# Patched-series transformer with windowed attention, full attention and two expert layers

A Trainium2 kernel in raw Bass, and a series of changes to it. Each change is traced through the code, then its result is given.

The kernel turns four images into 1024 tokens each and passes them, block by block, through windowed attention, gated experts, full attention, a batch norm and a routed feed-forward layer. Within a block every engine runs its own instruction stream, and counted semaphores order the streams. In `full` the loop runs over `ALLT` = 32 tiles of 128 queries: the tensor engine forms scores, the vector engine takes the negated row maximum, the scalar engine exponentiates into `p1`, and the tensor engine transposes the result so that it can be multiplied with `v1`. `p1` and `pT1` have two slots each, chosen by the tile's parity, and PSUM banks 0 to 3 alternate for the scores. The semaphores that hand a tile from one engine to the next rise by one per tile, so a wait for `i + 1` on one of them means that its step of tile `i` is finished.

## The inputs

The reference program's inputs, by name, type and shape:

~~~text
x: float32 [4, 64, 128, 64]
L0_tok_W: float32 [64, 1152]
L0_attn_wq: float32 [1024, 64]
L0_attn_wkv: float32 [128, 64]
L0_attn_wo: float32 [64, 1024]
L0_attn_q_norm_w: float32 [64]
L0_attn_k_norm_w: float32 [64]
L0_ffn_router_w: float32 [8, 64]
L0_ffn_w1: float32 [8, 64, 64]
L0_ffn_b1: float32 [8, 64]
L0_ffn_w2: float32 [8, 64, 64]
L0_ffn_b2: float32 [8, 64]
L1_attn_Wq: float32 [64, 64]
L1_attn_bq: float32 [64]
L1_attn_Wk: float32 [64, 64]
L1_attn_bk: float32 [64]
L1_attn_Wv: float32 [64, 64]
L1_attn_bv: float32 [64]
L1_attn_Wl: float32 [64, 64]
L1_attn_bl: float32 [64]
L1_attn_gamma: float32 [64]
L1_attn_beta: float32 [64]
L1_ffn_gate_w: float32 [64, 8]
L1_ffn_gate_b: float32 [8]
L1_ffn_w1: float32 [8, 64, 256]
L1_ffn_b1: float32 [8, 256]
L1_ffn_w2: float32 [8, 256, 64]
L1_ffn_b2: float32 [8, 64]
~~~

## The kernel

This version passes the check below. Parts that the changes do not touch are left out, as marked.

~~~python
from contextlib import ExitStack
import numpy as np
import concourse.bass as bass
from concourse import mybir
F32 = mybir.dt.float32
BF16 = mybir.dt.bfloat16
I32 = mybir.dt.int32
U32 = mybir.dt.uint32
ALU = mybir.AluOpType
ACT = mybir.ActivationFunctionType
X = mybir.AxisListType.X
P = 128
IMAGES, CH, T, V = 4, 64, 128, 64
D = 64
PATCH, STRIDE = 16, 8
NPATCH = T // STRIDE
SEQ = V * NPATCH
TILES = SEQ // P
ALLT = IMAGES * TILES
FREQ = PATCH // 2 + 1
HEADS = 16
PAIRS = HEADS // 2
WINDOW = 128
CHUNK = 32
CHUNKS = SEQ // CHUNK
SPAN = WINDOW + CHUNK
EARLY = WINDOW // CHUNK
NQ = 4
E = 8
F1 = 256
FCH = E * F1 // P
GROUP_TILES = 4
GROUPS = ALLT // GROUP_TILES
GT = GROUP_TILES * P
CAPACITY = -(-5 * IMAGES * SEQ // (4 * E))
LN_EPS = 1e-5
BN_EPS = 1e-5
RMS_EPS = 1.1920929e-07
HUGE = 3.4028235e38
HALF = 512
Q_COLS, K_COLS, MOE_COLS, Q1_COLS = 0, 2 * PAIRS * P, 2 * (PAIRS + 1) * P, 2 * (PAIRS + 1) * P + E * D
K1_COLS = Q1_COLS + P
PROJ = K1_COLS + P
FFN_COLS = FCH * P + E
SLOT_TILES = E * CAPACITY // P
HALF_TILES = SLOT_TILES // 2
SLOT_ROWS = CAPACITY // SLOT_TILES
CHUNKS_X = HALF_TILES // 4
PER_EXPERT = CAPACITY // P
class Chain:
    def __init__(self, engine, sem):
        self.engine, self.sem, self.n = engine, sem, 0
    def step(self, ins):
        self.n += 1
        ins.then_inc(self.sem, 1)
        self.engine.wait_ge(self.sem, self.n)
def program(nc, inp, out, sent_rows, answered_rows):
    with ExitStack() as ctx:
        def sb(name, shape, dt=F32):
            return ctx.enter_context(nc.sbuf_tensor(name, shape, dt))
        def sem(name):
            return ctx.enter_context(nc.semaphore(name))
        ps = ctx.enter_context(nc.psum_tensor("ps", [P, 8, HALF], F32))
# ... lines 64 to 159 left out
        S = sems
        late = [k for k in loaded if k not in early and k not in ("tok_w", "dft")]
        LATER = 16 * (len(late) + 5)
# ... lines 163 to 166 left out
        def bc(ap, n):
            return ap.unsqueeze(2).to_broadcast([ap.shape[0], ap.shape[1], n])
        def rows(ap, n):
            return ap.unsqueeze(1).to_broadcast([ap.shape[0], n, ap.shape[1]])
# ... lines 171 to 191 left out
        def split_bias(v, ch, b, parts, high, low, rest):
# ... lines 193 to 198 left out
            ch.step(v.scalar_tensor_tensor(out=parts, in0=high, scalar=part_of[:, 0:1], in1=rest, op0=ALU.mult,
                                           op1=ALU.add))
        def half_rows(w):
            return slice(D * w, D * w + D)
        def both_products(banks, cols):
# ... lines 204 to 207 left out
        def both_banks(first):
            return ps[:, first:first + 2, :].rearrange("p a n -> p (a n)")
        def turn_normed(pe, at):
            pe.wait_ge(S["xn_ready"], 1)
            for j in range(TILES // 2):
                ins = nc.tensor.transpose(bank[at + j // 2][:, P * (j % 2):P * (j % 2) + P], xn[:, j].rearrange("p w d -> p (w d)"), ident[:])
                if j % 2:
                    ins.then_inc(S["xT_psum"], 1)
        def turned_scalar(a, at):
            a.wait_ge(S["xT_psum"], 1)
            nc.scalar.activation(xT[:, 0:HALF // 2], bank[at][:, 0:HALF // 2], ACT.Copy)
        def turned_vector(v, at):
            v.wait_ge(S["xT_psum"], 2)
            v.tensor_copy(xT[:, HALF // 2:], bank[at + 1][:, 0:HALF // 2])
        def setup(block):
# ... lines 223 to 286 left out
            def _(pe):
                pe.wait_ge(S["tok_loaded"], 32)
                w = sbuf["tok_w"]
                for o in range(D):
                    for j in range(2):
                        ins = nc.tensor.matmul(bank[0][D * j:D * j + D, o * STRIDE:(o + 1) * STRIDE], w[:, o, :],
                                               sbuf["dft"][:, j * STRIDE:(j + 1) * STRIDE], start=True, stop=True)
                ins.then_inc(S["tok_done"], 1)
                pe.wait_ge(S["h_ready"], 1)
                nc.tensor.matmul(bank[1][:, 0:D], bvrep[:], sbuf["wl1"][:], start=True, stop=True)
                for r in range(2):
                    ins = nc.tensor.matmul(bank[1][half_rows(r), D:2 * D], sbuf["wvT1"][:], sbuf["wl1"][:], start=True,
                                           stop=True)
                ins.then_inc(S["proj_done"], 1)
                pe.wait_ge(S["xn_ready"], 1)
                pe.wait_ge(S["x_loaded"], 16)
                for r in range(STRIDE):
                    ins = token_products(r)
                ins.then_inc(S["prod_done"], 1)
            @block.scalar
            def _(a):
                load_x(nc.scalar, 0, S["x_loaded"])
                a.wait_ge(S["prod_done"], 1)
                nc.scalar.activation(tokensT, bank[5][:], ACT.Copy)
        def load_x(sp, b, s):
            sp.dma_start(xb[:], inp["x"][bass.ds(b, 1)].rearrange("b p r s -> (b p) r s")).then_inc(s, 16)
        def token_products(r):
            for w in range(2):
                ins = nc.tensor.matmul(bank[5][D * w:D * w + D, :], weff[:, r, :], xb[:, r, w * HALF:(w + 1) * HALF],
                                       start=(r == 0), stop=(r == STRIDE - 1))
            return ins
        def turn_halves(src, done):
            for j in range(TILES // 2):
                ins = nc.tensor.transpose(bank[3][:, P * j:P * j + P], src[:, P * j:P * j + P], ident[:])
            ins.then_inc(done, 1)
        def tokens(block):
            @block.tensor
            def _(pe):
                turn_halves(tokensT, S["tok_done"])
                turn_normed(pe, 1)
            @block.scalar
            def _(a):
                a.wait_ge(S["tok_done"], 1)
                nc.scalar.activation(h[:].rearrange("p (w j) d -> p j w d", w=2),
                                     bank[3][:].rearrange("p (j w d) -> p j w d", w=2, d=D), ACT.Copy).then_inc(S["h_ready"], 1)
                turned_scalar(a, 1)
            @block.vector
            def _(v):
                ch = Chain(v, S["dve_chain"])
                v.wait_ge(S["h_ready"], 1)
                layernorm(v, ch, h[:], xn_in_order, tmp, moe, st, TILES)
                turned_vector(v, 1)
        PAIR_ORDER = (PAIRS, *range(PAIRS))
        UNITS = 2 * len(PAIR_ORDER)
        K_SUMS, K_VALUES, K_NORMS = 3, 4, 6
        Q_SUMS = (12, 20)
        ROPE = (sbuf["rope_cos"], sbuf["rope_sin"])
        def project(block):
            @block.tensor
            def _(pe):
                def k_sums():
                    pe.wait_ge(S["square_done"], 1)
                    for i in range(TILES):
                        ins = nc.tensor.matmul(bank[7][:, i:i + 1], k_squares[:, P * i:P * i + P],
                                               sbuf["by_head"][:, 0:1], start=True, stop=True)
                    ins.then_inc(S["v_psum"], 1)
                def token_values():
                    pe.wait_ge(S["v_dve"], 1)
                    for j in range(TILES // 2):
                        for w in range(2):
                            ins = nc.tensor.matmul(bank[6 + w][:, D * j:D * j + D], xT[half_rows(w), P * j:P * j + P],
                                                   sbuf["wv0"][half_rows(w), :], start=True, stop=True)
                    ins.then_inc(S["v_psum"], 1)
                def k_norms():
                    pe.wait_ge(S["v_act"], 1)
                    pe.wait_ge(S["k_root"], 1)
                    for w in range(2):
                        ins = nc.tensor.matmul(bank[6 + w][:], ones[:], diag[:, w * HALF:(w + 1) * HALF], start=True,
                                               stop=True)
                    ins.then_inc(S["v_psum"], 1)
# ... lines 367 to 396 left out
            def _(a):
                for u, pair in enumerate(PAIR_ORDER):
                    a.wait_ge(S["prod_done"], 2 * u + 1)
                    src = both_banks(2 * (2 * u % 3))
                    if pair < PAIRS:
                        nc.scalar.activation(sq[:, :, pair, :], src.rearrange("p (c t) -> p c t", t=CHUNK),
                                             ACT.Square).then_inc(S["square_done"], 1)
                    else:
                        nc.scalar.activation(k_squares, src, ACT.Square).then_inc(S["square_done"], 1)
                    if 2 * u == K_VALUES:
                        a.wait_ge(S["v_psum"], 2)
                        nc.scalar.activation(values.rearrange("p (w n) d -> p w (n d)", w=2), ps[:, 6:8, 0:HALF // 2],
                                             ACT.Copy).then_inc(S["v_act"], 1)
            @block.sync
            def _(sp):
                n = 0
                sp.wait_ge(S["v_act"], 1)
                sp.wait_ge(S["set_ready"], 1)
                for s in range(NQ):
                    low = CHUNK * s
                    sp.dma_start(vwin[0:P - low, NQ + s::NQ, :], values[low:P, 0:TILES - 1, :]).then_inc(S["x_loaded"], 16)
                    n += 1
                    if s:
                        sp.dma_start(vwin[P - low:P, s::NQ, :], values[0:low, :, :]).then_inc(S["x_loaded"], 16)
                        n += 1
                for s in range(NQ):
                    for q in range(NQ):
                        sp.dma_start(vrem[CHUNK * q:CHUNK * q + CHUNK, s::NQ, :],
                                     values[CHUNK * s:CHUNK * s + CHUNK, :, :]).then_inc(S["x_loaded"], 16)
                        n += 1
                sp.wait_ge(S["x_loaded"], 16 * n)
            @block.vector
            def _(v):
# ... lines 430 to 439 left out
                for s in range(UNITS):
                    u, c = divmod(s, 2)
                    v.wait_ge(S["proj_done"], s + 1)
                    if u >= 2:
                        v.wait_ge(S["rot_done"], u - 1)
                    v.tensor_tensor(prod[:, u % 2, c, :], both_banks(2 * (s % 3)), ROPE[c][:],
                                    ALU.mult).then_inc(S["prod_done"], 1)
                    if s == K_SUMS:
                        v.wait_ge(S["v_psum"], 1)
                        ch.step(v.tensor_scalar(rk[:], bank[7][:, 0:TILES], D * RMS_EPS, None, ALU.add))
                        v.sem_inc(S["v_dve"], 1)
                        one_over_root(v, ch, rk[:], rk[:])
                        v.tensor_tensor(diag[:].rearrange("p (i k) -> p i k", k=P), rows(ident[:], TILES), bc(rk[:], P),
                                        ALU.mult).then_inc(S["k_root"], 1)
                    if s == K_NORMS:
                        v.wait_ge(S["v_psum"], 3)
                        v.scalar_tensor_tensor(out=kT[:, WINDOW:], in0=k_turned, scalar=wqk[:, 0:1], in1=both_banks(6),
                                               op0=ALU.mult, op1=ALU.mult).then_inc(S["v_dve"], 1)
                    if s == Q_SUMS[0]:
                        q_sums(0)
                q_sums(1)
                one_over_root(v, ch, rqflat, rqflat)
            @block.gpsimd
            def _(g):
                g.memset(vwin[:, 0:NQ, :], 0.0).then_inc(S["set_ready"], 1)
                for u, pair in enumerate(PAIR_ORDER):
                    g.wait_ge(S["prod_done"], 2 * u + 2)
                    dst, first, second = k_turned, prod[:, u % 2, 0, :], prod[:, u % 2, 1, :]
                    if pair < PAIRS:
                        dst = qT[:, :, pair, :]
                        first, second = (z.rearrange("p (c t) -> p c t", t=CHUNK) for z in (first, second))
                    g.tensor_tensor(dst, first, second, ALU.add).then_inc(S["rot_done"], 1)
        def windowed(block, b):
            @block.sync
            def _(sp):
                load_x(sp, b + 1, S["x_loaded"])
                sp.wait_ge(S["x_loaded"], 16)
            def s_banks(c):
                return slice(2 * (c % 2), 2 * (c % 2) + 2)
            def row_max(c):
                return ps[:, s_banks(c), HALF - 2:HALF]
            @block.tensor
            def _(pe):
# ... lines 483 to 503 left out
                def turn(c):
                    pe.wait_ge(S["scaled"], c + 1)
                    if c >= 1:
                        pe.wait_ge(S["pT_ready"], c)
                    for q in range(NQ + 1):
                        for r in range(2):
# ... lines 510 to 512 left out
                def values(c):
                    pe.wait_ge(S["pT_ready"], c + 1)
                    if c >= 1:
                        pe.wait_ge(S["oT_ready"], c)
                    for own_keys in range(2):
                        for hh in range(2):
                            for e in range(2):
# ... lines 520 to 525 left out
                                else:
                                    nc.tensor.matmul(o, vwin[:, c, :], pT[:, c % 2, P * q:P * q + P], start=True,
                                                     stop=True, skip_group_check=True)
                    ins.then_inc(S["pv_done"], 1)
                for n in range(CHUNKS + 4):
                    if n < CHUNKS:
# ... lines 532 to 534 left out
                    if n >= 4:
                        values(n - 4)
                pe.wait_ge(S["oT_ready"], CHUNKS)
                for p in range(PAIRS):
                    for w in range(2):
# ... lines 540 to 550 left out
            def _(v):
                ch = Chain(v, S["dve_chain"])
                for n in range(CHUNKS + 3):
# ... lines 554 to 563 left out
                    if c >= 0:
                        v.wait_ge(S["transposed"], c + 1)
                        if c >= 2:
                            v.wait_ge(S["pv_done"], c - 1)
                        v.tensor_copy(pT[:, c % 2, :].rearrange("p (q r t) -> p r q t", r=2, t=D),
                                      ps[:, 4:6, 0:(NQ + 1) * D].rearrange("p r (q t) -> p r q t", t=D)).then_inc(
                                          S["pT_ready"], 1)
                    c = n - 1
                    if 0 <= c < CHUNKS:
                        v.wait_ge(S["exp_done"], NQ * (c + 1))
                        v.reciprocal(small[:, c % 4, 3, :], small[:, c % 4, 2, :]).then_inc(S["sums_inverted"], 1)
                v.wait_ge(S["wo_done"], 1)
                v.tensor_tensor(res[:, bass.ds(b * TILES, TILES), :].rearrange("p (w j) d -> p j w d", w=2),
                                h[:].rearrange("p (w j) d -> p j w d", w=2),
                                bank[3][:].rearrange("p (j w d) -> p j w d", w=2, d=D), ALU.add)
            @block.gpsimd
            def _(g):
                for c in range(CHUNKS):
                    g.wait_ge(S["sums_inverted"], c + 1)
                    if c >= 2:
                        g.wait_ge(S["transposed"], c - 1)
                    g.tensor_tensor(probs[:, c % 3, :, 0:P], probs[:, c % 3, :, 0:P], bc(small[:, c % 4, 3, :], P),
                                    ALU.mult)
                    g.tensor_tensor(own[:, c % 2, :].rearrange("p (q k) -> p q k", q=NQ), probs[:, c % 3, :, P:SPAN],
                                    bc(small[:, c % 4, 3, :], CHUNK), ALU.mult).then_inc(S["scaled"], 1)
            @block.scalar
            def _(a):
                def outputs(c):
                    a.wait_ge(S["pv_done"], c + 1)
                    nc.scalar.activation(oT[:, :, CHUNK * c:CHUNK * (c + 1)].rearrange("p (h a) t -> p h a t", h=2),
                                         ps[:, 6:8, 0:P].rearrange("p h (a t) -> p h a t", t=CHUNK),
                                         ACT.Copy).then_inc(S["oT_ready"], 1)
                for c in range(CHUNKS):
                    a.wait_ge(S["bias_ready"], c + 1)
                    if c >= 3:
                        a.wait_ge(S["transposed"], c - 2)
                    for q in range(NQ):
                        if q == 2 and c >= 4:
                            outputs(c - 4)
                        e, hh = divmod(q, 2)
                        nc.scalar.activation(probs[:, c % 3, q, :],
                                             bank[2 * (c % 2) + e][:, SPAN * hh:SPAN * hh + SPAN], ACT.Exp,
                                             bias=small[:, c % 4, 1, q:q + 1], scale=rq[:, c, e, hh:hh + 1],
                                             accum_out=small[:, c % 4, 2, q:q + 1]).then_inc(S["exp_done"], 1)
                for c in range(CHUNKS - 4, CHUNKS):
                    outputs(c)
                a.wait_ge(S["proj_done"], 1)
                nc.scalar.activation(outT, bank[0][:], ACT.Copy).then_inc(S["v_act"], 1)
                a.wait_ge(S["tok_done"], 1)
                nc.scalar.activation(tokensT, bank[5][:], ACT.Copy)
# ... lines 614 to 635 left out
        def normalize(v, ch):
            for at in of_round:
                ch.step(v.tensor_reduce(sn[0][:, at], res[:, at, :], X, ALU.add))
                ch.step(v.tensor_scalar(sn[1][:, at], sn[0][:, at], 1.0 / D, None, ALU.mult))
                v.tensor_tensor(hl[:, at, :], res[:, at, :], bc(sn[1][:, at], D), ALU.subtract).then_inc(S["high_done"], 1)
            for k, at in enumerate(of_round):
                v.wait_ge(S["rest_done"], k + 1)
# ... lines 643 to 646 left out
            for b in range(IMAGES):
                at = tiles_of(b)
                v.tensor_tensor(normed_in_order[:, b], hl[:, at, :].rearrange("p (w j) d -> p w j d", w=2),
                                bc(sn[4][:, at], D).rearrange("p (w j) d -> p w j d", w=2),
                                ALU.mult).then_inc(S["xn_ready"], 1)
        def add_normed(g):
# ... lines 653 to 656 left out
        def squares_of(a):
            for k, at in enumerate(of_round):
                a.wait_ge(S["high_done"], k + 1)
                nc.scalar.activation(squared[:, at, :], hl[:, at, :], ACT.Square).then_inc(S["rest_done"], 1)
        def turn_image(pe, b, at):
            pe.wait_ge(S["xn_ready"], b + 1)
            for j in range(TILES // 2):
                ins = nc.tensor.transpose(bank[at][:, P * j:P * j + P], normed_pairs[:, b, j], ident[:])
            ins.then_inc(S["xT_psum"], 1)
        def keep_turned(a, b, at):
            a.wait_ge(S["xT_psum"], b + 1)
            nc.scalar.activation(turned_all[:, b], bank[at][:], ACT.Copy).then_inc(S["xT_act"], 1)
        def image_products(banks, cols, b):
            for w in range(2):
                ins = nc.tensor.matmul(bank[banks + w][:], proj_w[half_rows(w), cols], turned_all[half_rows(w), b],
                                       start=True, stop=True)
            return ins
        def experts(block):
            comb = lg[7]
            @block.tensor
            def _(pe):
                for b in range(IMAGES):
                    turn_image(pe, b, b)
                for b in range(IMAGES):
                    pe.wait_ge(S["xT_act"], b + 1)
                    for j in range(TILES // 2):
                        for w in range(2):
                            col = E * (TILES // 2 * b + j)
                            ins = nc.tensor.matmul(bank[6 + w][:, col:col + E], turned_all[half_rows(w), b, P * j:P * j + P],
                                                   sbuf["router"][half_rows(w), :], start=True, stop=True)
                ins.then_inc(S["tok_done"], 1)
                def hidden(n):
                    b, k = divmod(n, E // 2)
                    if n >= 2:
                        pe.wait_ge(S["exp_done"], n - 2 + 2)
                    image_products(2 * (n % 2), slice(MOE_COLS + P * k, MOE_COLS + P * k + P), b).then_inc(S["proj_done"], 1)
                def outputs(i):
# ... lines 694 to 698 left out
                    if i >= 2:
                        pe.wait_ge(S["prod_done"], i - 1)
                    at = 4 + 2 * (i % 2)
                    for r in range(2):
                        nc.tensor.matmul(bank[at + r][:, 0:HALF // 2], part_rows[half_rows(r)],
                                         moe_b2[half_rows(r)].rearrange("p (k r d) -> p r k d", r=2, d=D)[:, r],
                                         start=True, stop=True, skip_group_check=True)
                    for k in range(E // 2):
                        for r in range(2):
                            ins = nc.tensor.matmul(bank[at + r][:, D * k:D * k + D],
                                                   hT[half_rows(r), b % 2, k, P * t:P * t + P], moe_w2[half_rows(r), k, :],
                                                   start=False, stop=True, skip_group_check=True)
                    ins.then_inc(S["pv_done"], 1)
                for n in range(2 * (E // 2)):
                    hidden(n)
# ... lines 714 to 719 left out
            def _(a):
                squares_of(a)
                for b in range(IMAGES):
                    keep_turned(a, b, b)
                a.wait_ge(S["h_ready"], 1)
                nc.scalar.activation(lg[1], lg[0], ACT.Exp).then_inc(S["exp_done"], 1)
                for n in range(IMAGES * (E // 2)):
                    b, k = divmod(n, E // 2)
                    a.wait_ge(S["proj_done"], n + 1)
                    if b >= 2 and k == 0:
                        a.wait_ge(S["pv_done"], TILES * (b - 1))
                    nc.scalar.activation(hT[:, b % 2, k], both_banks(2 * (n % 2)), ACT.Gelu,
                                         bias=sbuf["moe_b1"][:, k:k + 1]).then_inc(S["exp_done"], 1)
            @block.vector
            def _(v):
# ... lines 735 to 765 left out
                for i in range(ALLT):
                    b, t = divmod(i, TILES)
                    w, j = divmod(t, TILES // 2)
                    v.wait_ge(S["pv_done"], i + 1)
                    if i >= 4:
                        v.wait_ge(S["scaled"], i - 3)
                    at = 4 + 2 * (i % 2)
                    gate = comb[:, ALLT // 2 * w + TILES // 2 * b + j, :].rearrange("p (k r) -> p r k", r=2)
                    v.tensor_tensor(yw[:, i % 4].rearrange("p (r k) d -> p r k d", r=2),
                                    ps[:, at:at + 2, 0:HALF // 2].rearrange("p r (k d) -> p r k d", d=D),
                                    gate.unsqueeze(3).to_broadcast([P, 2, E // 2, D]),
                                    ALU.mult).then_inc(S["prod_done"], 1)
# ... lines 778 to 781 left out
            def _(g):
                ch = Chain(g, S["pool_chain"])
                add_normed(g)
                for i in range(ALLT):
                    g.wait_ge(S["prod_done"], i + 1)
                    if i % 2:
                        g.tensor_tensor(quarters_sum[:, :, i // 2, :], yw[:, i % 4, 0:4, :], yw[:, i % 4, 4:8, :],
                                        ALU.add).then_inc(S["scaled"], 1)
                    else:
                        ch.step(g.tensor_tensor(yw[:, i % 4, 0:4, :], yw[:, i % 4, 0:4, :], yw[:, i % 4, 4:8, :], ALU.add))
                        g.tensor_tensor(halves_sum[:, :, i // 2, :], yw[:, i % 4, 0:2, :], yw[:, i % 4, 2:4, :],
                                        ALU.add).then_inc(S["scaled"], 1)
        qT1 = big1_flat[:, 2 * ALLT * D:4 * ALLT * D].rearrange("p (b n) -> p b n", b=IMAGES)
        kT1 = xflat[:, 0:4 * SEQ].rearrange("p (b n) -> p b n", b=IMAGES)
        v1 = xflat[:, 4 * SEQ:6 * SEQ].rearrange("p (i d) -> p i d", d=D)
        p1 = big2[:, 0:2, :]
        pT1 = big2[:, 2:4, :]
        def full(block):
            @block.tensor
            def _(pe):
                def projections(b):
                    pe.wait_ge(S["xT_act"], b + 1)
                    if b:
                        pe.wait_ge(S["h_ready"], b)
                        pe.wait_ge(S["square_done"], b)
                        pe.wait_ge(S["v_act"], b)
                    for n, first in enumerate((Q1_COLS, K1_COLS)):
                        image_products(2 * n, slice(first, first + P), b).then_inc(S["proj_done"], 1)
                    for j in range(TILES // 2):
                        for w in range(2):
                            ins = nc.tensor.matmul(bank[4 + w][:, D * j:D * j + D],
                                                   turned_all[half_rows(w), b, P * j:P * j + P],
                                                   wvl[half_rows(w), :], start=True, stop=True)
                    ins.then_inc(S["proj_done"], 1)
                turn_image(pe, 0, 6)
                turn_image(pe, 1, 7)
                for b in range(IMAGES):
                    projections(b)
                    if b + 2 < IMAGES:
                        turn_image(pe, b + 2, 6 + b)
                def scores(i):
                    if i == 0:
                        pe.wait_ge(S["h_ready"], IMAGES)
                        pe.wait_ge(S["square_done"], IMAGES)
                    if i >= 2:
                        pe.wait_ge(S["exp_done"], i - 1)
                    b, t = divmod(i, TILES)
                    for w in range(2):
                        ins = nc.tensor.matmul(bank[2 * (i % 2) + w][:], qT1[half_rows(w), b, P * t:P * t + P],
                                               kT1[half_rows(w), b, w * HALF:(w + 1) * HALF], start=True, stop=True)
                    ins.then_inc(S["scores_done"], 1)
                def turn(i):
                    pe.wait_ge(S["exp_done"], i + 1)
                    if i == 0:
                        pe.wait_ge(S["v_act"], IMAGES)
                    else:
                        pe.wait_ge(S["pT_ready"], i)
                    for k in range(8):
                        for r in range(2):
                            ins = nc.tensor.transpose(bank[4 + r][:, D * k:D * k + D],
                                                      p1[half_rows(r), i % 2, P * k:P * k + P],
                                                      ident[half_rows(r), half_rows(r)])
                    ins.then_inc(S["transposed"], 1)
                def values(i):
                    pe.wait_ge(S["pT_ready"], i + 1)
                    if i >= 1:
                        pe.wait_ge(S["last"], i)
                    for k in range(8):
                        for r in range(2):
                            ins = nc.tensor.matmul(bank[6 + r][:, 0:D], pT1[half_rows(r), i % 2, P * k:P * k + P],
                                                   v1[half_rows(r), TILES * (i // TILES) + k, :], start=(k == 0),
                                                   stop=(k == 7))
                    ins.then_inc(S["pv_done"], 1)
                for n in range(ALLT + 2):
                    if n < ALLT:
                        scores(n)
                    if 1 <= n < ALLT + 1:
                        turn(n - 1)
                    if n >= 2:
                        values(n - 2)
            @block.scalar
            def _(a):
                squares_of(a)
                keep_turned(a, 0, 6)
                keep_turned(a, 1, 7)
                for b in range(IMAGES):
                    a.wait_ge(S["proj_done"], 3 * b + 1)
                    nc.scalar.activation(qT1[:, b], both_banks(0), ACT.Identity, bias=bq[:, 0:1],
                                         scale=1.0 / D).then_inc(S["h_ready"], 1)
                    a.wait_ge(S["proj_done"], 3 * b + 3)
                    nc.scalar.activation(v1[:, tiles_of(b), :].rearrange("p (w j) d -> p w (j d)", w=2),
                                         ps[:, 4:6, 0:HALF // 2], ACT.Copy).then_inc(S["v_act"], 1)
                    if b + 2 < IMAGES:
                        keep_turned(a, b + 2, 6 + b)
                for n in range(ALLT + 1):
                    if n < ALLT:
                        a.wait_ge(S["bias_ready"], n + 1)
                        if n >= 2:
                            a.wait_ge(S["transposed"], n - 1)
                        nc.scalar.activation(p1[:, n % 2, :], both_banks(2 * (n % 2)), ACT.Exp, bias=sn[1][:, n:n + 1],
                                             accum_out=sn[2][:, n:n + 1]).then_inc(S["exp_done"], 1)
                    i = n - 1
                    if i >= 0:
                        a.wait_ge(S["transposed"], i + 1)
                        if i >= 2:
                            a.wait_ge(S["pv_done"], i - 1)
                        nc.scalar.activation(pT1[:, i % 2, :].rearrange("p (k r t) -> p r k t", r=2, t=D),
                                             ps[:, 4:6, :].rearrange("p r (k t) -> p r k t", t=D),
                                             ACT.Copy).then_inc(S["pT_ready"], 1)
            @block.vector
            def _(v):
                ch = Chain(v, S["dve_chain"])
                normalize(v, ch)
                for b in range(IMAGES):
                    v.wait_ge(S["proj_done"], 3 * b + 2)
                    v.tensor_scalar(kT1[:, b], both_banks(2), bk[:, 0:1], None, ALU.add).then_inc(S["square_done"], 1)
                for n in range(ALLT + 2):
                    if n < ALLT:
                        v.wait_ge(S["scores_done"], n + 1)
                        v.tensor_reduce(sn[1][:, n:n + 1], both_banks(2 * (n % 2)), X, ALU.max,
                                        negate=True).then_inc(S["bias_ready"], 1)
                    i = n - 1
                    if 0 <= i < ALLT:
                        v.wait_ge(S["exp_done"], i + 1)
                        ch.step(v.reciprocal(sn[0][:, i:i + 1], sn[2][:, i:i + 1]))
                    i = n - 2
                    if i >= 0:
                        v.wait_ge(S["pv_done"], i + 1)
                        ch.step(v.scalar_tensor_tensor(out=hl[:, i, :], in0=bank[6][:, 0:D], scalar=sn[0][:, i:i + 1],
                                                       in1=vbias[:], op0=ALU.mult, op1=ALU.add))
                        v.scalar_tensor_tensor(out=hl[:, i, :], in0=bank[7][:, 0:D], scalar=sn[0][:, i:i + 1],
                                               in1=hl[:, i, :], op0=ALU.mult, op1=ALU.add).then_inc(S["last"], 1)
            @block.gpsimd
            def _(g):
                add_normed(g)
        big1_tok = big1_flat[:, 0:ALLT * D].rearrange("p (i d) -> p i d", d=D)
        def batchnorm(block):
            @block.sync
            def _(sp):
                for dst, k in ((ffn_w, "ffn_w"), (ffn_w2, "ffn_w2"), (ffn_b1, "ffn_b1"), (spare_rows, "spare_rows")):
                    sp.dma_start(dst, inp[k]).then_inc(S["x_loaded"], 16)
                sp.dma_start(ffn_b2.rearrange("p e d -> p (e d)"),
                             inp["ffn_b2"].to_broadcast([P, E * D])).then_inc(S["x_loaded"], 16)
                for k in range(E):
                    sp.dma_start(sent_rows[CAPACITY * k:CAPACITY * (k + 1), :].rearrange("(p t) d -> p t d", p=P),
                                 zeros[:, 0:D].unsqueeze(1).to_broadcast([P, CAPACITY // P, D])).then_inc(S["zero_done"], 16)
                sp.wait_ge(S["x_loaded"], 16 * 5)
                sp.wait_ge(S["zero_done"], 16 * E)
            q4 = [slice(TILES * g, TILES * g + TILES) for g in range(IMAGES)]
            @block.tensor
            def _(pe):
                for step in range(2):
                    if step:
                        pe.wait_ge(S["square_done"], 1)
                    src = (hl, big1_tok)[step]
                    for g in range(IMAGES):
                        ins = nc.tensor.matmul(bank[step][:], ones_mean[:], src[:, q4[g], :], start=(g == 0),
                                               stop=(g == IMAGES - 1))
                    ins.then_inc(S["proj_done"], 1)
            @block.scalar
            def _(a):
                a.wait_ge(S["h_ready"], 1)
                nc.scalar.activation(big1_tok[:], hl[:], ACT.Square).then_inc(S["square_done"], 1)
            @block.vector
            def _(v):
                ch = Chain(v, S["dve_chain"])
                v.wait_ge(S["proj_done"], 1)
                ch.step(v.tensor_reduce(mean_row[:], bank[0][:].rearrange("p (i d) -> p d i", d=D), X, ALU.add))
                ch.step(v.tensor_tensor(hl[:], hl[:], rows(mean_row[:], ALLT), ALU.subtract))
                v.sem_inc(S["h_ready"], 1)
                v.memset(ten_k[:, 0, :], 1e4)
                v.memset(ten_k[:, 1, :], -1e4)
                v.wait_ge(S["proj_done"], 2)
                ch.step(v.tensor_reduce(var_row[:], bank[1][:].rearrange("p (i d) -> p d i", d=D), X, ALU.add))
                ch.step(v.tensor_scalar(var_row[:], var_row[:], BN_EPS, None, ALU.add))
                one_over_root(v, ch, mean_row[:], var_row[:])
                ch.step(v.tensor_copy(var_row[:], mean_row[:]))
                ch.step(v.tensor_tensor(var_row[:], var_row[:], gammarow[:], ALU.mult))
                ch.step(v.tensor_tensor(hl[:], hl[:], rows(var_row[:], ALLT), ALU.mult))
                ch.step(v.tensor_tensor(hl[:], hl[:], rows(betarow[:], ALLT), ALU.add))
                ch.step(v.scalar_tensor_tensor(out=res[:], in0=hl[:], scalar=0.0, in1=res[:], op0=ALU.max, op1=ALU.add))
        G = GROUP_TILES
# ... lines 964 to 974 left out
        maski = vwin[:].rearrange("p c d -> p (c d)")[:, 2 * G * D:3 * G * D].bitcast(I32)
        y_out = vrem[:].rearrange("p (g i) d -> p g (i d)", i=G)
        sa = [st_all[:, k, :] for k in range(8)]
        PAIR_TILES = ALLT // 2
        COLS = 2 * E
        def in_order(e, f):
            return hid[:, e % 2, f, :].rearrange("p (t a s) -> p a t s", a=2, s=SLOT_ROWS)
        def both(n):
            return ps[:, 2 * (n % 3):2 * (n % 3) + 2, 0:CAPACITY // 2].rearrange("p a (t s) -> p a t s", s=SLOT_ROWS)
        def routed(block):
            @block.tensor
            def _(pe):
                for j in range(PAIR_TILES):
                    if j % 4 == 0:
                        pe.wait_ge(S["xn_ready"], j // 4 + 1)
                    ins = nc.tensor.transpose(bank[j // 4][:, P * (j % 4):P * (j % 4) + P],
                                              xn_all[:, 2 * j:2 * j + 2, :].rearrange("p a d -> p (a d)"), ident[:])
                    if j % 4 == 3:
                        ins.then_inc(S["xT_psum"], 1)
                for j in range(PAIR_TILES):
                    if j % 4 == 0:
                        pe.wait_ge(S["xT_act"], j // 4 + 1)
                    for a in range(2):
                        r = slice(D * a, D * a + D)
                        ins = nc.tensor.matmul(bank[6 + a][:, E * j:E * j + E], xn_turned[r, j, :],
# ... lines 1000 to 1006 left out
                for t in range(HALF_TILES):
                    if t % 4 == 0:
                        pe.wait_ge(S[f"back{t // 4}"], 16)
                    ins = nc.tensor.transpose(bank[t // 4][:, P * (t % 4):P * (t % 4) + P], came[:, t, :], ident[:])
                    if t % 4 == 3:
                        ins.then_inc(S["turned_back"], 1)
# ... lines 1013 to 1041 left out
            def _(a):
                for k in range(PAIR_TILES // 4):
                    a.wait_ge(S["xT_psum"], k + 1)
                    nc.scalar.activation(xn_turned[:, 4 * k:4 * k + 4, :].rearrange("p j n -> p (j n)"), bank[k][:],
                                         ACT.Copy).then_inc(S["xT_act"], 1)
                a.wait_ge(S["h_ready"], 1)
                nc.scalar.activation(la[1], la[0], ACT.Exp).then_inc(S["exp_done"], 1)
                for k in range(0, HALF_TILES // 4, 2):
                    a.wait_ge(S["turned_back"], k + 1)
                    nc.scalar.activation(came_turned[:, 4 * k:4 * k + 4, :].rearrange("p j n -> p (j n)"), bank[k][:],
                                         ACT.Copy).then_inc(S["low_done"], 1)
                for e in range(E):
                    n = 2 * e
                    a.wait_ge(S["proj_done"], n + 1)
                    if e >= 2:
                        a.wait_ge(S["y_psum"], e - 1)
                    nc.scalar.activation(in_order(e, 0), both(n), ACT.Relu,
                                         bias=ffn_b1[:, n:n + 1]).then_inc(S["hid_act"], 1)
            @block.vector
            def _(v):
# ... lines 1062 to 1140 left out
                for gg in range(GROUPS):
# ... lines 1142 to 1152 left out
                    v.tensor_tensor(y_out[:, gg, :], y_finite, res[:, at, :].rearrange("p i d -> p (i d)"),
                                    ALU.add).then_inc(S["last"], 1)
            @block.gpsimd
            def _(g):
                g.wait_ge(S["slots_ready"], 1)
                for i in range(ALLT):
                    g.indirect_dma_start(sent_rows, bass.IndirectOffsetOnAxis(send_to[:, i:i + 1].bitcast(U32), 0),
                                         xn_all[:, i, :], None).then_inc(S["sent"], 16)
                g.wait_ge(S["slots_ready"], 2)
                g.wait_ge(S["stored"], 16 * E)
                for i in range(ALLT):
                    g.indirect_dma_start(fetched[:, i, :], None, answered_rows,
                                         bass.IndirectOffsetOnAxis(fetch_from[:, i:i + 1].bitcast(U32), 0)).then_inc(
                                             S[f"got{i // G}"], 16)
            @block.sync
            def _(sp):
                sp.wait_ge(S["sent"], 16 * ALLT)
                back = sent_rows[0:E * CAPACITY, :].rearrange("(p t h) d -> p t (h d)", h=2, t=HALF_TILES)
                for k in range(CHUNKS_X):
                    sp.dma_start(came[:, 4 * k:4 * k + 4, :], back[:, 4 * k:4 * k + 4, :]).then_inc(S[f"back{k}"], 16)
                store = answered_rows.rearrange("(p e j) d -> p e j d", e=E, j=PER_EXPERT)
                for e in range(E):
                    sp.wait_ge(S["y_ready"], e + 1)
                    sp.dma_start(store[:, e], answers[:, e]).then_inc(S["stored"], 16)
                for gg in range(GROUPS):
                    sp.wait_ge(S["last"], gg + 1)
                    sp.dma_start(out[:, gg * G:gg * G + G, :], y_out[:, gg, :].rearrange(
                        "p (i d) -> p i d", d=D)).then_inc(S["x_loaded"], 16)
                sp.wait_ge(S["x_loaded"], 16 * GROUPS)
# ... lines 1182 to 1190 left out
def constants():
# ... lines 1192 to 1199 left out
    c["rope_cos"] = np.tile(np.cos(theta), (2, 1)).astype(f)
    c["rope_sin"] = np.tile(np.sin(theta) * sign, (2, 1)).astype(f)
    t = np.arange(CHUNK)
    c["row_of_t"] = np.tile(np.eye(CHUNK, dtype=f), (1, NQ))
# ... lines 1204 to 1211 left out
    c["first_weight"] = np.tile(np.arange(E, 0, -1, dtype=f), (P, 1))
    return c
def layouts(i):
    def two(a):
        return np.concatenate([a, a], axis=0)
# ... lines 1217 to 1248 left out
def kernel(**inputs):
# ... lines 1250 to 1253 left out
    for name, a in {**constants(), **layouts(inputs)}.items():
        a = np.ascontiguousarray(a)
        arrays[f"in_{name}"] = a
        args[name] = nc.dram_tensor(f"in_{name}", a.shape, mybir.dt.from_np(a.dtype), kind="ExternalInput").ap()
    out = nc.dram_tensor("out", (IMAGES * SEQ, D), F32, kind="ExternalOutput").ap()
    sent = nc.dram_tensor("sent_rows", (E * CAPACITY + IMAGES * SEQ, D), F32, kind="Internal").ap()
    answered = nc.dram_tensor("answered_rows", (E * CAPACITY, D), F32, kind="Internal").ap()
# ... lines 1261 to 1264 left out
~~~

## The check

Each version is built for the chip and then run in the instruction-level simulator with its race detector on. The run must end, and the outputs must be finite and agree with the reference within bounds. A version can fail by a data race (a PSUM bank conflict among them), a semaphore race, a deadlock, NaN or inf, wrong values, a read of memory that it has not written, or a refusal by the build. The simulator fills memory that was never written with NaN and refuses most reads of bytes that still belong to an earlier tile.

## Change 1, to the kernel above

~~~diff
--- before.py
+++ after.py
@@ -796,6 +796,9 @@
         v1 = xflat[:, 4 * SEQ:6 * SEQ].rearrange("p (i d) -> p i d", d=D)
         p1 = big2[:, 0:2, :]
         pT1 = big2[:, 2:4, :]
+        oT1 = big2[:, 4, 0:2 * P].rearrange("p (a q) -> p a q", a=2)
+        def of_half(turned_tile, r):
+            return turned_tile.rearrange("p (k r t) -> p r k t", r=2, t=D)[:, r]
         def full(block):
             @block.tensor
             def _(pe):
@@ -836,6 +839,7 @@
                         pe.wait_ge(S["v_act"], IMAGES)
                     else:
                         pe.wait_ge(S["pT_ready"], i)
+                        pe.wait_ge(S["pTr_ready"], i)
                     for k in range(8):
                         for r in range(2):
                             ins = nc.tensor.transpose(bank[4 + r][:, D * k:D * k + D],
@@ -844,20 +848,28 @@
                     ins.then_inc(S["transposed"], 1)
                 def values(i):
                     pe.wait_ge(S["pT_ready"], i + 1)
+                    pe.wait_ge(S["pTr_ready"], i + 1)
+                    if i >= 1:
+                        pe.wait_ge(S["oT_ready"], i)
+                    for k in range(8):
+                        ins = nc.tensor.matmul(bank[6][half_rows(k % 2), 0:P], v1[:, TILES * (i // TILES) + k, :],
+                                               pT1[:, i % 2, P * k:P * k + P], start=(k < 2), stop=(k >= 6),
+                                               skip_group_check=True)
+                    ins.then_inc(S["pv_done"], 1)
+                def both_sums(i):
+                    pe.wait_ge(S["oT_ready"], i + 1)
                     if i >= 1:
                         pe.wait_ge(S["last"], i)
-                    for k in range(8):
-                        for r in range(2):
-                            ins = nc.tensor.matmul(bank[6 + r][:, 0:D], pT1[half_rows(r), i % 2, P * k:P * k + P],
-                                                   v1[half_rows(r), TILES * (i // TILES) + k, :], start=(k == 0),
-                                                   stop=(k == 7))
-                    ins.then_inc(S["pv_done"], 1)
-                for n in range(ALLT + 2):
+                    nc.tensor.matmul(bank[7][:, 0:D], oT1[:, i % 2, :], both_halves[:], start=True,
+                                     stop=True).then_inc(S["wo_done"], 1)
+                for n in range(ALLT + 3):
                     if n < ALLT:
                         scores(n)
                     if 1 <= n < ALLT + 1:
                         turn(n - 1)
-                    if n >= 2:
+                    if n >= 3:
+                        both_sums(n - 3)
+                    if 2 <= n < ALLT + 2:
                         values(n - 2)
             @block.scalar
             def _(a):
@@ -873,21 +885,26 @@
                                          ps[:, 4:6, 0:HALF // 2], ACT.Copy).then_inc(S["v_act"], 1)
                     if b + 2 < IMAGES:
                         keep_turned(a, b + 2, 6 + b)
-                for n in range(ALLT + 1):
+                for n in range(ALLT + 3):
+                    i = n - 3
+                    if i >= 0:
+                        a.wait_ge(S["pv_done"], i + 1)
+                        if i >= 2:
+                            a.wait_ge(S["wo_done"], i - 1)
+                        nc.scalar.activation(oT1[:, i % 2, :], bank[6][:, 0:P], ACT.Copy).then_inc(S["oT_ready"], 1)
+                    i = n - 1
+                    if 0 <= i < ALLT:
+                        a.wait_ge(S["transposed"], i + 1)
+                        if i >= 2:
+                            a.wait_ge(S["pv_done"], i - 1)
+                        nc.scalar.activation(of_half(pT1[:, i % 2, :], 0), bank[4].rearrange("p (k t) -> p k t", t=D),
+                                             ACT.Copy).then_inc(S["pT_ready"], 1)
                     if n < ALLT:
                         a.wait_ge(S["bias_ready"], n + 1)
                         if n >= 2:
                             a.wait_ge(S["transposed"], n - 1)
                         nc.scalar.activation(p1[:, n % 2, :], both_banks(2 * (n % 2)), ACT.Exp, bias=sn[1][:, n:n + 1],
                                              accum_out=sn[2][:, n:n + 1]).then_inc(S["exp_done"], 1)
-                    i = n - 1
-                    if i >= 0:
-                        a.wait_ge(S["transposed"], i + 1)
-                        if i >= 2:
-                            a.wait_ge(S["pv_done"], i - 1)
-                        nc.scalar.activation(pT1[:, i % 2, :].rearrange("p (k r t) -> p r k t", r=2, t=D),
-                                             ps[:, 4:6, :].rearrange("p r (k t) -> p r k t", t=D),
-                                             ACT.Copy).then_inc(S["pT_ready"], 1)
             @block.vector
             def _(v):
                 ch = Chain(v, S["dve_chain"])
@@ -895,22 +912,25 @@
                 for b in range(IMAGES):
                     v.wait_ge(S["proj_done"], 3 * b + 2)
                     v.tensor_scalar(kT1[:, b], both_banks(2), bk[:, 0:1], None, ALU.add).then_inc(S["square_done"], 1)
-                for n in range(ALLT + 2):
+                for n in range(ALLT + 3):
                     if n < ALLT:
                         v.wait_ge(S["scores_done"], n + 1)
                         v.tensor_reduce(sn[1][:, n:n + 1], both_banks(2 * (n % 2)), X, ALU.max,
                                         negate=True).then_inc(S["bias_ready"], 1)
                     i = n - 1
                     if 0 <= i < ALLT:
+                        v.wait_ge(S["transposed"], i + 1)
+                        if i >= 2:
+                            v.wait_ge(S["pv_done"], i - 1)
+                        v.tensor_copy(of_half(pT1[:, i % 2, :], 1), bank[5].rearrange("p (k t) -> p k t", t=D)).then_inc(
+                            S["pTr_ready"], 1)
                         v.wait_ge(S["exp_done"], i + 1)
                         ch.step(v.reciprocal(sn[0][:, i:i + 1], sn[2][:, i:i + 1]))
-                    i = n - 2
+                    i = n - 3
                     if i >= 0:
-                        v.wait_ge(S["pv_done"], i + 1)
-                        ch.step(v.scalar_tensor_tensor(out=hl[:, i, :], in0=bank[6][:, 0:D], scalar=sn[0][:, i:i + 1],
-                                                       in1=vbias[:], op0=ALU.mult, op1=ALU.add))
+                        v.wait_ge(S["wo_done"], i + 1)
                         v.scalar_tensor_tensor(out=hl[:, i, :], in0=bank[7][:, 0:D], scalar=sn[0][:, i:i + 1],
-                                               in1=hl[:, i, :], op0=ALU.mult, op1=ALU.add).then_inc(S["last"], 1)
+                                               in1=vbias[:], op0=ALU.mult, op1=ALU.add).then_inc(S["last"], 1)
             @block.gpsimd
             def _(g):
                 add_normed(g)
~~~

The change has `values` in `full` form transposed outputs in `bank[6]`, keeps them in `oT1`, sums both halves by `both_sums`, and splits the copy into `pT1` between the scalar and vector engines. Two things are to be checked: whether the reordered waits on `pT_ready`, `pTr_ready`, `oT_ready`, `wo_done` and `last` form no cycle, and whether each buffer and bank is read before its next overwrite.

In pass `n` the work can be listed in one line: `scores(n)`, the scalar copy of `bank[6]`, `turn(n - 1)`, the vector's maximum, the two copies into `pT1`, the vector's reciprocal, the exponential, `both_sums(n - 3)`, `values(n - 2)`, the vector's last statement. This keeps each engine's own program order. `turn(n - 1)` needs `exp_done`, `pT_ready` and `pTr_ready` from pass `n - 1`; `both_sums(n - 3)` needs `oT_ready` from this pass and `last` from the pass before. Every wait points backwards in the list or to an earlier pass, so no circle exists.

Both copies into `pT1` wait for `pv_done` at `i - 1`, so `values(i - 2)` has read the slot, and their columns are disjoint. `oT1` waits for `wo_done` at `i - 1`. Tile `i` rewrites banks 4, 5, 6 and 7 only after `pT_ready`, `pTr_ready`, `oT_ready` and `last` reach `i`. In `bank[6]` the starts at `k` 0 and 1 lie on partitions 0-63 and 64-127; the Trainium skill's PSUM page limits a start's clearing to the quadrants written. `p1` and banks 0 to 3 keep their waits on `transposed` and `exp_done`, so every tile is read before its overwrite.

Verdict: it passes the check.

Result: the version passed the check.

## Change 2, on top of change 1

This one passes the check and is taken as given; a later change starts from it.

~~~diff
--- before.py
+++ after.py
@@ -33,6 +33,7 @@
 GROUPS = ALLT // GROUP_TILES
 GT = GROUP_TILES * P
 CAPACITY = -(-5 * IMAGES * SEQ // (4 * E))
+IDLE_PRODUCTS = 11
 LN_EPS = 1e-5
 BN_EPS = 1e-5
 RMS_EPS = 1.1920929e-07
@@ -338,7 +339,7 @@
                 turned_vector(v, 1)
         PAIR_ORDER = (PAIRS, *range(PAIRS))
         UNITS = 2 * len(PAIR_ORDER)
-        K_SUMS, K_VALUES, K_NORMS = 3, 4, 6
+        K_SUMS, K_VALUES, K_NORMS, K_SCALED = 3, 4, 8, 9
         Q_SUMS = (12, 20)
         ROPE = (sbuf["rope_cos"], sbuf["rope_sin"])
         def project(block):
@@ -451,7 +452,7 @@
                         one_over_root(v, ch, rk[:], rk[:])
                         v.tensor_tensor(diag[:].rearrange("p (i k) -> p i k", k=P), rows(ident[:], TILES), bc(rk[:], P),
                                         ALU.mult).then_inc(S["k_root"], 1)
-                    if s == K_NORMS:
+                    if s == K_SCALED:
                         v.wait_ge(S["v_psum"], 3)
                         v.scalar_tensor_tensor(out=kT[:, WINDOW:], in0=k_turned, scalar=wqk[:, 0:1], in1=both_banks(6),
                                                op0=ALU.mult, op1=ALU.mult).then_inc(S["v_dve"], 1)
@@ -671,10 +672,14 @@
                 ins = nc.tensor.matmul(bank[banks + w][:], proj_w[half_rows(w), cols], turned_all[half_rows(w), b],
                                        start=True, stop=True)
             return ins
+        def idle_products(at, n=IDLE_PRODUCTS, moved=proj_w[:, 0:HALF]):
+            for _ in range(n):
+                nc.tensor.matmul(bank[at][:], ident[:], moved, start=True, stop=True)
         def experts(block):
             comb = lg[7]
             @block.tensor
             def _(pe):
+                idle_products(7)
                 for b in range(IMAGES):
                     turn_image(pe, b, b)
                 for b in range(IMAGES):
@@ -816,6 +821,7 @@
                                                    turned_all[half_rows(w), b, P * j:P * j + P],
                                                    wvl[half_rows(w), :], start=True, stop=True)
                     ins.then_inc(S["proj_done"], 1)
+                idle_products(5)
                 turn_image(pe, 0, 6)
                 turn_image(pe, 1, 7)
                 for b in range(IMAGES):
@@ -1004,6 +1010,7 @@
         def routed(block):
             @block.tensor
             def _(pe):
+                idle_products(5)
                 for j in range(PAIR_TILES):
                     if j % 4 == 0:
                         pe.wait_ge(S["xn_ready"], j // 4 + 1)
~~~

## Change 3, on top of change 2

~~~diff
--- before.py
+++ after.py
@@ -324,6 +324,7 @@
             @block.tensor
             def _(pe):
                 turn_halves(tokensT, S["tok_done"])
+                idle_products(5, 6, xflat[:, 0:HALF])
                 turn_normed(pe, 1)
             @block.scalar
             def _(a):
@@ -911,6 +912,14 @@
                             a.wait_ge(S["transposed"], n - 1)
                         nc.scalar.activation(p1[:, n % 2, :], both_banks(2 * (n % 2)), ACT.Exp, bias=sn[1][:, n:n + 1],
                                              accum_out=sn[2][:, n:n + 1]).then_inc(S["exp_done"], 1)
+                    i = n - 1
+                    if i >= 0:
+                        a.wait_ge(S["transposed"], i + 1)
+                        if i >= 2:
+                            a.wait_ge(S["pv_done"], i - 1)
+                        nc.scalar.activation(pT1[:, i % 2, :].rearrange("p (k r t) -> p r k t", r=2, t=D),
+                                             ps[:, 4:6, :].rearrange("p r (k t) -> p r k t", t=D),
+                                             ACT.Copy).then_inc(S["pT_ready"], 1)
             @block.vector
             def _(v):
                 ch = Chain(v, S["dve_chain"])
@@ -918,25 +927,22 @@
                 for b in range(IMAGES):
                     v.wait_ge(S["proj_done"], 3 * b + 2)
                     v.tensor_scalar(kT1[:, b], both_banks(2), bk[:, 0:1], None, ALU.add).then_inc(S["square_done"], 1)
-                for n in range(ALLT + 3):
+                for n in range(ALLT + 2):
                     if n < ALLT:
                         v.wait_ge(S["scores_done"], n + 1)
                         v.tensor_reduce(sn[1][:, n:n + 1], both_banks(2 * (n % 2)), X, ALU.max,
                                         negate=True).then_inc(S["bias_ready"], 1)
                     i = n - 1
                     if 0 <= i < ALLT:
-                        v.wait_ge(S["transposed"], i + 1)
-                        if i >= 2:
-                            v.wait_ge(S["pv_done"], i - 1)
-                        v.tensor_copy(of_half(pT1[:, i % 2, :], 1), bank[5].rearrange("p (k t) -> p k t", t=D)).then_inc(
-                            S["pTr_ready"], 1)
                         v.wait_ge(S["exp_done"], i + 1)
                         ch.step(v.reciprocal(sn[0][:, i:i + 1], sn[2][:, i:i + 1]))
-                    i = n - 3
+                    i = n - 2
                     if i >= 0:
-                        v.wait_ge(S["wo_done"], i + 1)
+                        v.wait_ge(S["pv_done"], i + 1)
+                        ch.step(v.scalar_tensor_tensor(out=hl[:, i, :], in0=bank[6][:, 0:D], scalar=sn[0][:, i:i + 1],
+                                                       in1=vbias[:], op0=ALU.mult, op1=ALU.add))
                         v.scalar_tensor_tensor(out=hl[:, i, :], in0=bank[7][:, 0:D], scalar=sn[0][:, i:i + 1],
-                                               in1=vbias[:], op0=ALU.mult, op1=ALU.add).then_inc(S["last"], 1)
+                                               in1=hl[:, i, :], op0=ALU.mult, op1=ALU.add).then_inc(S["last"], 1)
             @block.gpsimd
             def _(g):
                 add_normed(g)
@@ -1010,7 +1016,6 @@
         def routed(block):
             @block.tensor
             def _(pe):
-                idle_products(5)
                 for j in range(PAIR_TILES):
                     if j % 4 == 0:
                         pe.wait_ge(S["xn_ready"], j // 4 + 1)
~~~

The change adds idle matmuls on `xflat` to `tokens`, drops those in `routed`, and in `full` adds a whole-tile scalar copy into `pT1` and rewrites the vector loop without its own copy. Two things are to be checked: whether `pTr_ready` reaches the counts that `turn` and `values` wait for, and whether `transposed` reaches `i + 1` in every pass of the added copy.

`pTr_ready` was raised by the vector's `tensor_copy` out of `bank[5]`, which the diff deletes. `turn(1)`, in tensor pass 2, still waits for it at 1, and `values(0)` does too. The count stays 0, so the tensor engine stops there. `transposed` rises at most 32 times, while the added copy runs to `n` = 34 and asks for 33 at `n` = 33. Both are faults, yet another event comes before either deadlock can be established.

In scalar pass 1 the kept copy writes `of_half(pT1[:, i % 2, :], 0)` for tile 0. The exponential follows; it waits for `bias_ready` at 2, which depends on `scores(1)` and says nothing of that copy. Then the added copy writes all of `pT1[:, 0, :]`, half 0 included, after waiting only for `transposed` at 1, already met. No wait on `pT_ready` stands between the two scalar writes of the same bytes.

Both carry the same `bank[4]` numbers, as `turn(1)` is blocked, so a chip would not be harmed by this overlap and would hang instead. The check meets the unordered write first.

Verdict: it fails with a data race.

Result: the version failed with a data race.

~~~text
RaceCondition: Single-core race (core 0)
WRITE(big2) without proper synchronization with prior op WRITE(big2) which is Activation instruction #737, but this WRITE is only synchronized with Activation instructions through #736.
Prior Instruction I-4635 : ACT Activation wait:S[transposed]>=1 out=[dt.float32@big2_set+2048:[[8192, 128], [128, 8], [1, 64]]] in=[dt.float32@ps_set+2048:[[4096, 128], [1, 512]], 0, 1, 0] func=ActivationFunctionType.Copy  update:S[pT_ready]++1
Current Instruction I-4639 : ACT Activation wait:S[transposed]>=1 out=[dt.float32@big2_set+2048:[[8192, 128], [64, 2], [128, 8], [1, 64]]] in=[dt.float32@ps_set+2048:[[4096, 128], [1, 1024]], 0, 1, 0] func=ActivationFunctionType.Copy  update:S[pT_ready]++1
~~~

## Change 4, on top of change 1

~~~diff
--- before.py
+++ after.py
@@ -839,7 +839,6 @@
                         pe.wait_ge(S["v_act"], IMAGES)
                     else:
                         pe.wait_ge(S["pT_ready"], i)
-                        pe.wait_ge(S["pTr_ready"], i)
                     for k in range(8):
                         for r in range(2):
                             ins = nc.tensor.transpose(bank[4 + r][:, D * k:D * k + D],
~~~

The change removes the wait on `pTr_ready` from `turn` in `full`, leaving the waits on `exp_done` and `pT_ready`. Two things are to be checked: whether the remaining waits ensure that the vector engine has copied the previous tile out of `bank[5]` before `turn` overwrites it, and whether `values` still waits for both halves of `pT1` before reading them.

`turn(i)` transposes into `bank[4]` and `bank[5]`. The scalar engine empties `bank[4]` and raises `pT_ready`; the vector engine empties `bank[5]` with the `tensor_copy` that raises `pTr_ready`. Take `turn(1)` in tensor pass 2. It waits for `exp_done` at 2 and `pT_ready` at 1. The second exponential waits for `bias_ready` at 2, raised by the vector's `tensor_reduce` of pass 1, and the copy of tile 0 out of `bank[5]` comes after that reduction. `pT_ready` speaks only for the scalar engine. `values(0)` does wait for `pTr_ready` at 1, but it is issued after `turn(1)` in the same pass.

Nothing therefore holds the transposes of tile 1 off `bank[5]` while the vector engine reads tile 0. The Trainium skill's PSUM page calls a tensor write against a vector read of one bank and quadrant a collision, and the bytes themselves are overwritten.

`values(i)` still waits for `pT_ready` and `pTr_ready` at `i + 1`, so its reads of `pT1` follow both writes. The source of half 1 is what is left unprotected.

Verdict: it fails with a data race.

Result: the version failed with a data race.

~~~text
PsumBankConflict: PSUM bank conflict (core 0): PE WRITE(ps) and the earlier DVE READ(ps) both use PSUM bank 5, partitions 0-31, and nothing orders them: the earlier instruction is DVE instruction #960 and engine PE is only synchronized with DVE instructions through #959. Two engines may not access one 2048-byte PSUM bank within the same 32-partition quadrant at the same time, reads included and whether or not their bytes overlap (here partitions 0-127 on DVE and 0-127 on PE): the bank is one single-ported RAM per partition and the hardware does not arbitrate. On trn2 the NEFF runs to completion and NRT reports TRAINIUM_NC_ERROR_TYPE_PSUM_COLLISION (NRT_EXEC_COMPLETED_WITH_ERR, code 1004), a colliding read can return corrupted data and a colliding Activation or DVE write is mostly dropped; measured for every pairing of a PE write, an Activation read or write and a DVE read or write in one block, clean across quadrants and across banks. Order the two with a semaphore wait, or put them on different banks. (neuron-cc's scheduler fences such pairs, in a pass concourse does not run; Tile serializes the accesses to each PSUM bank.)
[cut]
~~~
